# A change to a kernel

A Trainium2 kernel in raw Bass. Each change is traced through the code before it is run; then its result is given, and at the end why.

## The inputs

From the reference program:

~~~python
kernel_name = 'mk_recurrent_d1_jaxref_r4_7fabcd'
_drawn_inputs = setup_inputs
def setup_inputs(seed: int=0):
    np.random.seed(seed)
    _w = jnp.asarray
    def _L0_attn_setup():
        import jax, jax.numpy as jnp
        import numpy as np
        B, S, D = (4, 512, 256)
        SCALE = 1.0 / np.sqrt(D)
        key = jax.random.key(seed)
        k1, k2, k3 = jax.random.split(key, 3)
        x = jax.random.normal(k1, (B, S, D), dtype=jnp.float32)
        bound = 1.0 / np.sqrt(D)
        W_qk = jax.random.uniform(k2, (D, D), minval=-bound, maxval=bound, dtype=jnp.float32)
        W_v = jax.random.uniform(k3, (D, D), minval=-bound, maxval=bound, dtype=jnp.float32)
        alibi_slope = jnp.full((1,), 0.5, dtype=jnp.float32)
        return {'x': x, 'W_qk': W_qk, 'W_v': W_v, 'alibi_slope': alibi_slope}
    _L0_attn_in = _L0_attn_setup()
    def _L0_ffn_setup():
        import math
        import jax, jax.numpy as jnp
        import numpy as np
        B, S, D, F, E = (8, 512, 256, 1024, 8)
        CAPACITY_FACTOR = 1.0
        key = jax.random.key(seed)
        k1, k2, k3, k4 = jax.random.split(key, 4)
        x = jax.random.normal(k1, (B, S, D), dtype=jnp.float32)
        Wr = jax.random.normal(k2, (D, E), dtype=jnp.float32) * (1.0 / math.sqrt(D))
        W1 = jax.random.normal(k3, (E, D, F), dtype=jnp.float32) * (1.0 / math.sqrt(D))
        W2 = jax.random.normal(k4, (E, F, D), dtype=jnp.float32) * (1.0 / math.sqrt(F))
        return {'x': x, 'Wr': Wr, 'W1': W1, 'W2': W2}
    _L0_ffn_in = _L0_ffn_setup()
    _d = {'L0_attn_x': _L0_attn_in['x'], 'L0_attn_W_qk': _L0_attn_in['W_qk'], 'L0_attn_W_v': _L0_attn_in['W_v'], 'L0_attn_alibi_slope': _L0_attn_in['alibi_slope'], 'L0_ffn_Wr': _L0_ffn_in['Wr'], 'L0_ffn_W1': _L0_ffn_in['W1'], 'L0_ffn_W2': _L0_ffn_in['W2']}
    _x0 = _d['L0_attn_x']
    _d['L0_attn_x'] = jax.random.normal(jax.random.fold_in(jax.random.key(seed), 1), (2, 2048, 256), dtype=_x0.dtype)
    del _x0
    return _d
def setup_inputs(seed=0):
    import zlib
    import numpy as np
    out = dict(_drawn_inputs(seed))
    spreads = {}
    factors = {'L0_attn_W_qk': 3.262}
    for name, (base, spread) in spreads.items():
        noise = np.random.default_rng([zlib.crc32(name.encode()), seed]).standard_normal(out[name].shape)
        drawn = base * np.exp(spread * noise) if base else spread * noise
        out[name] = jnp.asarray(drawn.astype(out[name].dtype))
    for name, factor in factors.items():
        out[name] = (out[name] * factor).astype(out[name].dtype)
    return out
~~~

## The kernel

This version passes the check below. Parts that the changes do not touch are left out, as marked.

~~~python
from contextlib import ExitStack
import concourse.bass as bass
from concourse import mybir
P = 128
B, S, D = 2, 2048, 256
E, F = 8, 1024
T = B * S
CAP = T // E
KD = D // P
NT = S // P
TILES = B * NT
GT = 4
GTOK = GT * P
NG = NT // GT
GROUPS = B * NG
NF = F // P
SJ = CAP // P
ROW = D + 8
# ... lines 19 to 22 left out
PIECES = WCOLS // PIECE
X_UP = 2.0 ** 2
ACC_DOWN = 2.0 ** -8 / X_UP
W_TOP = 14
E_TOP = 4
UNDO = 2.0 ** 8
SM_SCALE = 2.0 ** -4
P_UP = 2.0 ** 14
VCOLS = D + 2
EPS = 1e-5
HALVED = 6
PICK, SPLIT, QRY, VAL = -2, -1, 0, KD
RANK = HALVED
UNITS = HALVED + 1
LATE = GROUPS - 1
REST = TILES - GT
HB = 4
NX = 3
# ... lines 41 to 44 left out
F16 = mybir.dt.float16
I32 = mybir.dt.int32
# ... lines 47 to 62 left out
def layer_kernel(nc, x, w_qk, w_v, slope, w_r, w_e, out, slots, rows, tops, gates):
    with ExitStack() as ctx:
        def sb(name, shape, dt=F32):
            return ctx.enter_context(nc.sbuf_tensor(name, shape, dt))
        def sem(name):
            return ctx.enter_context(nc.semaphore(name))
# ... lines 69 to 75 stand in the diff
        wqk_h = sb("wqk_h", [P, KD, D], F16)
        wqk_l = sb("wqk_l", [P, KD, D], F16)
        wvr_h = sb("wvr_h", [P, KD, D + E], F16)
        wvr_l = sb("wvr_l", [P, KD, D + E], F16)
# ... lines 80 to 82 left out
        small_exp = sb("small_exp", [P, 3])
        small_up = sb("small_up", [P, 3])
        small_dn = sb("small_dn", [P, 3])
        score_mul = sb("score_mul", [P, 1])
        bias_mul = sb("bias_mul", [P, 1])
        value_mul = sb("value_mul", [P, 1])
        logit_mul = sb("logit_mul", [P, 1])
        empty = sb("empty", [P, ROW])
        xg = [sb(f"xg{k}", [P, GT, D]) for k in range(2)]
        so = [sb(f"so{k}", [P, GT, D]) for k in range(2)]
        xn = sb("xn", [P, GT, D])
# ... lines 94 to 96 left out
        halves = [xnr[k][:, :, 0:D].bitcast(F16) for k in range(NX)]
        xn_h = [halves[k][:, :, 0:D] for k in range(NX)]
        xn_l = [halves[k][:, :, D:2 * D] for k in range(NX)]
        note = [xnr[k][:, :, D:ROW] for k in range(NX)]
        stats = sb("stats", [P, GT, 6])
        mv = [sb(f"mv{k}", [P, GT, 2]) for k in range(2)]
        var = [sb(f"var{k}", [P, GT]) for k in range(2)]
        power = sb("power", [P, GT])
        rec = sb("rec", [P, GT])
        sq = sb("sq", [P, GT])
        sqv = sb("sqv", [P, GT])
        newton = sb("newton", [P, GT])
        rstd = [sb(f"rstd{k}", [P, GT]) for k in range(2)]
        xT = sb("xT", [P, NG + 1, GT, 2 * KD, P], F16)
# ... lines 111 to 162 left out
        hid_h = sb("hid_h", [P, HB, CAP], F16)
        hid_l = sb("hid_l", [P, HB, CAP], F16)
        gate = sb("gate", [P, SJ, D])
# ... lines 166 to 176 stand in the diff
        small_in = sem("small_in")
        slope_in = sem("slope_in")
# ... lines 179 to 182 left out
        slots_out = [sem(f"slots_out{k}") for k in range(NX)]
# ... lines 184 to 188 left out
        xT_in = [sem(f"xT_in{k}") for k in range(NX)]
# ... lines 190 to 193 left out
        consts_made = sem("consts_made")
        small_maxed = sem("small_maxed")
        small_turned = sem("small_turned")
# ... lines 197 to 203 stand in the diff
        values_ready = sem("values_ready")
        ready = sem("ready")
        bias_raw = sem("bias_raw")
        pool_step = sem("pool_step")
        dve_step = sem("dve_step")
        var_made = sem("var_made")
# ... lines 210 to 217 stand in the diff
        aux_read = sem("aux_read")
# ... lines 219 to 225 stand in the diff
        prob_set = sem("prob_set")
        slot_made = sem("slot_made")
# ... lines 228 to 319 left out
        def share(tiles, t, c):
            at = [q for q in range(2 * PIECES) if tiles[q] == t]
# ... lines 322 to 332 stand in the diff
            eng.sem_inc(passed, 1)
        @block.sync
        def _(sp):
            sp.dma_start(wsmall[:, 0], w_qk.rearrange("(k p) n -> p k n", p=P)).then_inc(small_in, 16)
            sp.dma_start(wsmall[:, 2, :, 0:E], w_r.rearrange("(k p) n -> p k n", p=P)).then_inc(small_in, 16)
            sp.dma_start(slope_c[:, :], slope.rearrange("(o n) -> o n", o=1).partition_broadcast(P)
                         ).then_inc(slope_in, 16)
# ... lines 340 to 344 left out
            def turn(g):
                at = key_slot(g // NG, g % NG)
# ... lines 347 to 354 stand in the diff
                sp.dma_start(out_g[g], xg[k][:, :, :]).then_inc(out_first[k], 16)
# ... lines 356 to 364 stand in the diff
            def group_s(g):
                sp.wait_ge(s_made, g * GT + GT)
                sp.dma_start(rows_g[g][:, :, D:2 * D], so[g % 2][:, :, :]).then_inc(rows_s[g % 2], 16)
# ... lines 368 to 377 left out
                sp.dma_start(wraw[k][:, :, :], w_k[e]).then_inc(w_in[k], 16)
            sp.wait_ge(small_in, 48)
# ... lines 380 to 389 stand in the diff
                    if g:
                        group_s(g - 1)
# ... lines 392 to 402 left out
                if t == FIRST_ROWS:
                    for k in range(NX):
                        sp.wait_ge(slots_out[k], len(range(k, GROUPS, NX)) * GT * 16)
# ... lines 406 to 414 left out
            for e in range(E):
                if e + 3 < E:
                    next_weights(e + 3)
# ... lines 418 to 424 stand in the diff
                if j < 2:
                    sp.wait_ge(mixed_pool, j + 1)
                else:
                    sp.wait_ge(mixed_dve, j - 1)
                sp.dma_start(out_g[LATE][:, j, :], last_s[:, j, :]).then_inc(out_last, 16)
            sp.wait_ge(out_last, GT * 16)
        @block.gpsimd
        def _(pool):
            g_ = nc.gpsimd
            count = [0]
            def step(ins):
                count[0] += 1
                ins.then_inc(pool_step, 1)
            def settle():
                pool.wait_ge(pool_step, count[0])
            step(g_.memset(empty[:, :], 0.0))
            settle()
            g_.memset(empty[:, D + TCOL:D + TCOL + 1], NOWHERE).then_inc(consts_made, 1)
            step(g_.memset(ident[:, :], 0.0))
            step(g_.memset(ones[:, :], 1.0))
            step(g_.memset(power[:, :], -0.5))
# ... lines 446 to 453 stand in the diff
                    allow_small_or_imprecise_dtypes=True).then_inc(consts_made, 1)
            g_.iota(taken[:, :], pattern=[[CAP, E]], base=0, channel_multiplier=0,
                    allow_small_or_imprecise_dtypes=True).then_inc(consts_made, 1)
            g_.iota(token[:, :], pattern=[[P, GT]], base=0, channel_multiplier=1,
                    allow_small_or_imprecise_dtypes=True).then_inc(consts_made, 1)
            for k in range(NX):
                g_.memset(note[k], 0.0).then_inc(consts_made, 1)
# ... lines 461 to 485 stand in the diff
                last.then_inc(xn_made, 1)
            def route(g):
                pool.wait_ge(aux_read, unit_no(g, RANK) + 1)
                step(g_.tensor_tensor(place[:, :, :], counts[:, 0:GT, :],
                                      taken[:, :].unsqueeze(1).to_broadcast([P, GT, E]), ALU.add))
# ... lines 491 to 500 left out
                step(g_.tensor_scalar(far[:, :], slot[:, :], -NOWHERE, None, ALU.add))
                step(g_.tensor_tensor(room[:, :], slot[:, :], limit[:, :], ALU.subtract))
                settle()
                step(g_.tensor_scalar(keep[:, :], room[:, :], 0.0, None, ALU.is_lt))
                settle()
# ... lines 506 to 521 stand in the diff
            pool.sem_inc(put_over, 1)
            for g in range(GROUPS):
                k = g % NX
# ... lines 525 to 531 stand in the diff
                settle()
                step(g_.tensor_scalar(token[:, :], token[:, :], float(GTOK), None, ALU.add))
# ... lines 534 to 566 left out
            def expert(e, k):
                for j in range(SJ):
# ... lines 569 to 571 left out
                    g_.tensor_tensor(b[:, D:2 * D], gate[:, j, :], b[:, D:2 * D], ALU.mult).then_inc(gated, 1)
# ... lines 573 to 594 left out
            for j in range(2):
                pool.wait_ge(s_made, REST + j + 1)
                g_.tensor_tensor(last_s[:, j, :], last_s[:, j, :], last_g[:, j, :], ALU.mult).then_inc(last_product, 1)
                pool.wait_ge(last_product, j + 1)
                g_.tensor_tensor(last_s[:, j, :], last_s[:, j, :], last_in[:, j, :], ALU.add).then_inc(mixed_pool, 1)
# ... lines 600 to 602 left out
        def _(dve):
            v = nc.vector
            count = [0]
            def step(ins):
                count[0] += 1
                ins.then_inc(dve_step, 1)
                dve.wait_ge(dve_step, count[0])
            def norm_stats(g, tiles):
                k = g % 2
                if 0 in tiles:
                    dve.wait_ge(x_in[k], (g // 2 + 1) * 16)
                for j in tiles:
                    last = v.bn_stats(stats[:, j, :], xg[k][:, j, :])
                if tiles:
# ... lines 617 to 625 stand in the diff
                v.tensor_scalar(var[g % 2][:, :], mv[g % 2][:, :, 1], EPS, None, ALU.add).then_inc(var_made, 1)
# ... lines 627 to 657 stand in the diff
            v.tensor_reduce(small_max[:, 2:3], wsmall[:, 2, :, 0:E], AX.XY, ALU.max, apply_absolute_value=True
                            ).then_inc(small_maxed, 1)
            def scales(top, exp, up, dn, bits=W_TOP):
                step(v.tensor_scalar(exp, top, 2.0 ** -100, None, ALU.max))
                step(v.tensor_scalar(exp.bitcast(I32), exp.bitcast(I32), 0x7F800000, None, ALU.bitwise_and))
# ... lines 663 to 681 stand in the diff
                dve.wait_ge(small_hi, 1)
                v.scalar_tensor_tensor(wqk_l[:, :, :], wsmall[:, 0], small_up[:, 0:1], wqk_h[:, :, :],
                                       ALU.mult, ALU.subtract).then_inc(ready, 1)
            def value_weights():
# ... lines 686 to 688 left out
                for k in range(KD):
                    dve.wait_ge(small_hi, 3 + k)
                    last = v.scalar_tensor_tensor(wvr_l[:, k, 0:D], tr_ps[k][:, 0:D], small_up[:, 1:2],
                                                  wvr_h[:, k, 0:D], ALU.mult, ALU.subtract)
                last.then_inc(values_ready, 1)
            def unit(g, n):
                if n == SPLIT:
                    split(g)
                    return
                if n == PICK:
                    choose(g)
                    return
                u = unit_no(g, n)
                a, at = aux[u % 2], key_slot(g // NG, g % NG)
                if g == 1 and n < VAL:
                    norm_stats(2, range(2 * n, 2 * n + 2))
                if n < HALVED:
                    dve.wait_ge(hi_made, half_no(g, n) + 1)
                if n < VAL:
                    v.scalar_tensor_tensor(qT_l[g % 2][:, n - QRY, :], a[:, :], ACC_DOWN, qT_h[g % 2][:, n - QRY, :],
                                           ALU.mult, ALU.subtract).then_inc(aux_read, 1)
                    if (g, n) == (1, VAL - 1):
                        norm_var(2)
                elif n < RANK:
                    j = n - VAL
                    v.scalar_tensor_tensor(v_l[:, at, j, :], a[:, 0:D], ACC_DOWN, v_h[:, at, j, 0:D],
                                           ALU.mult, ALU.subtract).then_inc(aux_read, 1)
                else:
                    dve.wait_ge(aux_full, u + 1)
                    v.tensor_copy(counts[:, :, :], a[:, 0:(GT + 1) * E].rearrange("p (j e) -> p j e", e=E)
                                  ).then_inc(aux_read, 1)
# ... lines 720 to 736 left out
            def score(t, c):
                n, w, k = chunk_no(t, c), chunk_blocks(t, c) * P, t % 2
                lo = S - P - t % NT * P + c * GTOK
                dve.wait_ge(score_full, n + 1)
                if (t, c) == (GT, 0):
                    dve.wait_ge(bias_rest, 1)
                last = v.tensor_tensor_reduce(sc[:, k, c * GTOK:c * GTOK + w], score_bank(t, n)[:, 0:w],
                                              bias[:, lo:lo + w], score_mul[:, 0:1], 3e38, ALU.add, ALU.min,
                                              cmin[:, k, c:c + 1])
                last.then_inc(score_read, 1)
                if c == chunks(t) - 1:
                    dve.wait_ge(score_read, n + 1)
                    if c:
                        v.tensor_reduce(rmin[:, k:k + 1], cmin[:, k, 0:c + 1], AX.X, ALU.min
                                        ).then_inc(least_made, 1)
                    else:
                        dve.sem_inc(least_made, 1)
            def low(t, c):
                n, w = chunk_no(t, c), chunk_blocks(t, c) * P
                cols = slice(c * GTOK, c * GTOK + w)
# ... lines 757 to 759 left out
            def finish(t):
# ... lines 761 to 763 left out
                if t >= REST + 2:
# ... lines 765 to 769 left out
                    v.tensor_tensor(last_s[:, j, :], last_s[:, j, :], last_in[:, j, :], ALU.add).then_inc(mixed_dve, 1)
# ... lines 771 to 773 left out
                v.tensor_scalar(so[g % 2][:, t % GT, :], pv_ps[k][:, 0:D], rinv[:, k:k + 1], value_mul[:, 0:1],
                                ALU.mult, ALU.mult).then_inc(s_made, 1)
            def largest(buf, q):
                m, cols = piece(q)
# ... lines 778 to 786 left out
            def scale(e, k):
# ... lines 788 to 796 left out
            def split_low(buf, e, k, q):
                m, cols = piece(q)
                dve.wait_ge(w_hi, e * 2 * PIECES + q + 1)
                v.scalar_tensor_tensor(w_l[k][:, m, cols], buf[:, m, cols], wup[k][:, m:m + 1], w_h[k][:, m, cols],
                                       ALU.mult, ALU.subtract).then_inc(w_lo, 1)
            def take_rows(e):
# ... lines 803 to 807 left out
                v.tensor_scalar(pk[k][:, :], enote[k][:, :, PCOL], ymul[k][:, 0:1], None, ALU.mult)
                v.tensor_scalar(get_idx[k][:, :], enote[k][:, :, TCOL], float(REST * P - 1), None, ALU.min)
                v.tensor_copy(put_idx[k][:, :], enote[k][:, :, TCOL]).then_inc(idx_made, 1)
            def hidden(m, f):
# ... lines 812 to 834 stand in the diff
                for c in steps(t):
                    if c < coming(t) and not ahead_of_low(t, c):
                        score(t + 1, c)
# ... lines 838 to 903 left out
        def _(act):
            a_ = nc.scalar
            act.dma_start(wsmall[:, 1], w_v.rearrange("(k p) n -> p k n", p=P)).then_inc(small_in, 16)
            act.dma_start(xg[0][:, :, :], x_g[0]).then_inc(x_in[0], 16)
            act.wait_ge(small_in, 48)
            act.dma_start(xg[1][:, :, :], x_g[1]).then_inc(x_in[1], 16)
            act.wait_ge(consts_made, 1)
            act.dma_start(slots.rearrange("(k p) r -> p k r", p=P),
                          empty[:, :].unsqueeze(1).to_broadcast([P, T // P, ROW])).then_inc(slots_empty, 16)
            def split(g):
# ... lines 914 to 928 stand in the diff
            def unit(g, n):
                if n == RANK:
                    return
                if n == SPLIT:
                    split(g)
                    return
                u = unit_no(g, n)
                a, at = aux[u % 2], key_slot(g // NG, g % NG)
                act.wait_ge(aux_full, u + 1)
                if n < VAL:
                    a_.activation(qT_h[g % 2][:, n - QRY, :], a[:, :], ACT.Copy, scale=ACC_DOWN).then_inc(hi_made, 1)
                else:
                    if g >= 2 and n == VAL:
                        act.wait_ge(below_made, g - 1)
                    a_.activation(logits[:, g % 2, n - VAL, :], a[:, D:D + E], ACT.Copy, scale=logit_mul[:, 0:1]
                                  ).then_inc(logits_made, 1)
                    a_.activation(v_h[:, at, n - VAL, 0:D], a[:, 0:D], ACT.Copy, scale=ACC_DOWN).then_inc(hi_made, 1)
            def probs(t, cs):
                k = t % 2
                act.wait_ge(least_made, t + 1)
                for c in cs:
                    cols = slice(c * GTOK, c * GTOK + chunk_blocks(t, c) * P)
# ... lines 951 to 957 left out
            def split_high(buf, e, k, q):
                m, cols = piece(q)
                act.wait_ge(w_scaled, e + 1)
                a_.activation(w_h[k][:, m, cols], buf[:, m, cols], ACT.Copy, scale=wup[k][:, m:m + 1]
                              ).then_inc(w_hi, 1)
            def hidden(m, f):
# ... lines 964 to 994 stand in the diff
                for c in steps(t):
                    if c < chunks(t):
# ... lines 997 to 1014 left out
            act.wait_ge(consts_made, 1)
# ... lines 1016 to 1018 left out
            def expert(e):
# ... lines 1020 to 1035 left out
                for j in range(SJ):
                    act.wait_ge(y_full, e * (SJ // 2) + j // 2 + 1)
                    act.wait_ge(done_made, e * SJ + SJ)
                    a_.activation(gate[:, j, :], y_ps[k][j], ACT.Silu, scale=pk[k][:, j:j + 1]).then_inc(gate_made, 1)
# ... lines 1040 to 1044 left out
        def _(pe):
            def product(ps, a_h, a_l, b_h, b_l, first, last, shared=False):
                pe.matmul(ps, a_h, b_h, start=first, stop=False, skip_group_check=shared)
                pe.matmul(ps, a_h, b_l, start=False, stop=False, skip_group_check=shared)
                return pe.matmul(ps, a_l, b_h, start=False, stop=last, skip_group_check=shared)
            def unit(g, n):
                if n < QRY:
                    return
                u = unit_no(g, n)
                a, at = aux[u % 2], key_slot(g // NG, g % NG)
                if u >= 2:
# ... lines 1056 to 1072 stand in the diff
                    j = n - VAL
                    for d in range(KD):
                        last = product(a[:, 0:D + E], xT[:, at, j, d, :], xT[:, at, j, KD + d, :],
                                       wvr_h[:, d, :], wvr_l[:, d, :], d == 0, d == KD - 1)
                else:
                    pe.wait_ge(chosen_made, g + 1)
                    pe.matmul(a[:, 0:GT * E], before[:, :], chosen[:, :, :], start=True, stop=False,
                              skip_group_check=True)
                    for j in range(GT - 1):
                        pe.matmul(a[:, (j + 1) * E:GT * E], ones[:, :],
                                  chosen[:, j:j + 1, :].to_broadcast([P, GT - 1 - j, E]),
                                  start=False, stop=False, skip_group_check=True)
                    for j in range(GT):
                        last = pe.matmul(a[:, GT * E:GT * E + E], ones[:, :], chosen[:, j, :], start=False,
                                         stop=j == GT - 1, skip_group_check=True)
                last.then_inc(aux_full, 1)
            def score(t, c):
                n, m, w, g = chunk_no(t, c), chunk_blocks(t, c), chunk_blocks(t, c) * P, t // GT
                at = key_slot(t // NT, c)
                if c == 0 and t % GT == 0:
                    pe.wait_ge(aux_read, unit_no(g, VAL - 1) + 1)
                if n >= 2:
                    pe.wait_ge(score_read, n - 1)
                rows_ = slice(t % GT * P, (t % GT + 1) * P)
                for d in range(KD):
                    last = product(score_bank(t, n)[:, 0:w], qT_h[g % 2][:, d, rows_], qT_l[g % 2][:, d, rows_],
                                   xT[:, at, 0:m, d, :], xT[:, at, 0:m, KD + d, :], d == 0, d == KD - 1)
                last.then_inc(score_full, 1)
# ... lines 1101 to 1109 left out
            def values(t, c):
                n, at = chunk_no(t, c), key_slot(t // NT, c)
                pe.wait_ge(pT_lo, n + 1)
                if c == chunks(t) - 1:
                    pe.wait_ge(aux_read, unit_no(t // GT, VAL + t % GT) + 1)
# ... lines 1115 to 1126 left out
            def up(e, f, k, first=False):
# ... lines 1128 to 1132 left out
                for d in range(KD):
                    cols = slice(d * F + f * P, d * F + (f + 1) * P)
# ... lines 1135 to 1137 left out
            def down(e, f, k, tiles=range(SJ)):
# ... lines 1139 to 1142 left out
                cols = slice(f * D, (f + 1) * D)
# ... lines 1144 to 1149 left out
            def warm_up(n):
                for _ in range(n):
                    pe.matmul(sc_ps[0][:, :], ones[:, :], before[:, :].unsqueeze(1).to_broadcast([P, 4, P]),
# ... lines 1153 to 1166 stand in the diff
                for j in range(KD):
                    last = pe.transpose(tr_ps[k][:, j * P:(j + 1) * P], wsmall[:, 1, j, k * P:(k + 1) * P], ident[:, :])
                last.then_inc(wv_turned, 1)
            pe.wait_ge(small_maxed, 1)
            pe.transpose(small_turn, small_max[:, :], ident[:, :]).then_inc(small_turned, 1)
# ... lines 1172 to 1189 stand in the diff
                for c in steps(t):
                    if c < coming(t):
                        score(t + 1, c)
# ... lines 1193 to 1206 left out
            def expert(e):
                k, o, more = e % 2, 1 - e % 2, e + 1 < E
                for f in range(NF):
# ... lines 1210 to 1220 left out
                    if more and e and f == 1:
                        pe.wait_ge(w_repeated, e)
                        pe.wait_ge(w_scaled, e + 1)
                        pe.transpose(w_back, wrep[:, :], ident[0:2, 0:2]).then_inc(w_told, 1)
                    if e + 2 < E and f == NF - 1:
# ... lines 1226 to 1228 left out
                        pe.transpose(w_turn, wmax[:, :], ident[:, :]).then_inc(w_turned, 1)
# ... lines 1230 to 1266 left out
~~~

## The check

Each version is built for the chip and then run in the instruction-level simulator with its race detector on. The run must end, and the outputs must be finite and agree with the reference within bounds. A version can fail by a data race, a semaphore race, a deadlock, NaN or inf, wrong values, a read of memory that it has not written, or a refusal by the build. The simulator fills memory that was never written with NaN and refuses most reads of bytes that still belong to an earlier tile. The race detector takes semaphore waits and drains, with what follows from them, as order. Queue order serves between TensorE's matmuls and transposes, except in the row-tile case below; on another engine it does not order a compute instruction's write after an earlier compute instruction's read, whatever the distance. It also counts as data races, when nothing orders them, two engines on one PSUM bank and 32-partition quadrant, reads included; two matmuls from different row tiles of one tiling mode into one bank and quadrant; and two Pool instructions in which different Q7 cores both read or both write the same 16 partitions, the cores being counted from each operand's start partition. A wait on an engine's compute instruction covers its earlier compute instructions. Most reads of SBUF or PSUM bytes last written under another tensor's name are refused, padding included.

## Change 1, to the kernel above

~~~diff
--- before.py
+++ after.py
@@ -69,7 +69,6 @@
         ident = sb("ident", [P, P])
         before = sb("before", [P, P], F16)
         ones = sb("ones", [P, P], F16)
-        ident_h = sb("ident_h", [P, P], F16)
         ranks = sb("ranks", [P, GT, E])
         bias = sb("bias", [P, S])
         slope_c = sb("slope_c", [P, 1])
@@ -166,11 +165,15 @@
         wall = gate.rearrange("p j d -> p (j d)")[:, 0:2 * P]
         back = [[backs[:, j, :] for j in range(SJ)],
                 [xg[j // 2].rearrange("p g d -> p (g d)")[:, j % 2 * 2 * D:(j % 2 + 1) * 2 * D] for j in range(SJ)]]
-        warm = sb("warm", [P, 4])
+        warm = sb("warm", [P, 5])
+        root = sb("root", [P, GT])
+        seed = [sb(f"seed{k}", [P, GT]) for k in range(2)]
+        seed_sq = sb("seed_sq", [P, GT])
+        seed_sqv = sb("seed_sqv", [P, GT])
         bank = [ctx.enter_context(nc.psum_tensor(f"bank{k}", [P, 512], F32)) for k in range(8)]
         sc_ps, tr_ps, pv_ps, aux = bank[0:2], bank[2:4], bank[4:6], bank[6:8]
         small_turn, small_back = bank[1][0:3, 0:P], bank[6][:, 0:3]
-        x_ps = [pv_ps[h][:, :].bitcast(F16) for h in range(2)]
+        x_ps = pv_ps
         w_turn, w_back = aux[0][0:2, 0:P], aux[1][:, 0:2]
         y_ps = [[bank[2 + 2 * k + j // 2][:, j % 2 * D:(j % 2 + 1) * D] for j in range(SJ)] for k in range(2)]
         x_in = [sem(f"x_in{k}") for k in range(2)]
@@ -197,7 +200,7 @@
         small_repeated = sem("small_repeated")
         small_spread = sem("small_spread")
         wv_turned = sem("wv_turned")
-        bias_made = sem("bias_made")
+        bias_scaled = sem("bias_scaled")
         masked = sem("masked")
         small_scaled = sem("small_scaled")
         small_hi = sem("small_hi")
@@ -210,8 +213,13 @@
         rstd_made = sem("rstd_made")
         xn_made = sem("xn_made")
         x_turned = sem("x_turned")
-        xT_front = sem("xT_front")
-        xT_rear = sem("xT_rear")
+        root_made = sem("root_made")
+        seed_made = sem("seed_made")
+        mean_made = sem("mean_made")
+        square_made = sem("square_made")
+        xT_hi = sem("xT_hi")
+        xT_lo = sem("xT_lo")
+        rows_back = [sem(f"rows_back{k}") for k in range(2)]
         xn_hi = sem("xn_hi")
         xn_lo = sem("xn_lo")
         aux_full = sem("aux_full")
@@ -219,7 +227,6 @@
         hi_made = sem("hi_made")
         logits_made = sem("logits_made")
         bias_rest = sem("bias_rest")
-        xn_rest = sem("xn_rest")
         below_made = sem("below_made")
         lexp_made = sem("lexp_made")
         chosen_made = sem("chosen_made")
@@ -322,11 +329,16 @@
             return [at[k] for k in part(len(at), t, c)]
         def piece(q):
             return q // PIECES, slice(q % PIECES * PIECE, (q % PIECES + 1) * PIECE)
-        def parts(g):
-            step = {0: 1, 1: 2}.get(g, GT)
-            return [slice(j, j + step) for j in range(0, GT, step)]
-        def parts_to(g, j):
-            return {0: j + 1, 1: GT + 1 + j // 2}.get(g, GT + 1 + g)
+        def var_to(g):
+            return 1 if g == 0 else g + 2
+        def tile_rows(g, h):
+            return xT[:, g, 2 * h:2 * h + 2, 0:KD, :], xT[:, g, 2 * h:2 * h + 2, KD:2 * KD, :]
+        def turned_tiles(h):
+            return x_ps[h][:, :].rearrange("p (j k t) -> p j k t", j=2, k=KD)
+        def made_to(g):
+            return g * GT + GT if g < 2 else GT + GT + g - 1
+        def rows_to(g):
+            return g - 1
         def turned_to(g):
             return ((g - 2) // NX + 1) * GT * 16
         def apart(eng):
@@ -347,8 +359,13 @@
                 if g > NG:
                     sp.wait_ge(score_full, chunk_no(NT, 0))
                 for j in range(GT):
-                    sp.wait_ge(xn_lo, parts_to(g, j))
+                    sp.wait_ge(xn_lo, rows_to(g))
                     sp.dma_start_transpose(xT[:, at, j, :, :], halves[g % NX][:, j, :]).then_inc(xT_in[g % NX], 16)
+            def rows_of(g):
+                sp.wait_ge(xT_lo, 2 * g + 2)
+                for j in range(GT):
+                    sp.dma_start_transpose(halves[g][:, j, :].rearrange("p (b d) -> p b d", d=P),
+                                           xT[:, g, j, :, :].rearrange("p b t -> p (b t)")).then_inc(rows_back[g], 16)
             def group_out(g):
                 k, n = g % 2, (g // 2 + 1) * 16
                 sp.wait_ge(x_in[k], n)
@@ -356,9 +373,7 @@
                 sp.dma_start(rows_g[g][:, :, 0:D], xg[k][:, :, :]).then_inc(rows_x[k], 16)
             def group_in(g):
                 k, n = g % 2, (g // 2 + 1) * 16
-                sp.wait_ge(xn_made, parts_to(g, GT - 1))
-                if g == 1:
-                    sp.wait_ge(xn_rest, 1)
+                sp.wait_ge(xn_made, made_to(g))
                 sp.wait_ge(out_first[k], n)
                 sp.wait_ge(rows_x[k], n)
                 sp.dma_start(xg[k][:, :, :], x_g[g + 2]).then_inc(x_in[k], 16)
@@ -380,10 +395,13 @@
             group_out(0)
             group_in(0)
             sp.dma_start(raw[:, :, :], w_k[0]).then_inc(w_in[1], 16)
+            rows_of(0)
             for t in range(REST):
                 g = t // GT
                 if t % GT == 0 and g + 1 < LATE and g + 1 != NG + 1:
                     group_out(g + 1)
+                if t == 1:
+                    rows_of(1)
                 if t % GT == 1:
                     if g + 1 <= NG:
                         group_in(g + 1)
@@ -418,7 +436,7 @@
                 if e + 2 < E:
                     next_rows(e + 2)
                 if e == E - 2:
-                    sp.wait_ge(xn_lo, parts_to(LATE, GT - 1))
+                    sp.wait_ge(xn_lo, rows_to(LATE))
                     sp.dma_start(last_in[:, :, :], x_g[LATE]).then_inc(last_x, 16)
                 gates_out(e)
             for j in range(GT):
@@ -446,8 +464,6 @@
             settle()
             g_.affine_select(out=ident[:, :], in_=ident[:, :], compare_op=ALU.not_equal, fill=1.0, base=0,
                              pattern=[[-1, P]], channel_multiplier=1).then_inc(consts_made, 1)
-            g_.affine_select(out=ident_h[:, :], in_=ones[:, :], compare_op=ALU.is_equal, fill=0.0, base=0,
-                             pattern=[[-1, P]], channel_multiplier=1).then_inc(consts_made, 1)
             g_.affine_select(out=before[:, :], in_=ones[:, :], compare_op=ALU.is_gt, fill=0.0, base=0,
                              pattern=[[1, P]], channel_multiplier=-1).then_inc(consts_made, 1)
             g_.iota(ranks[:, :, :], pattern=[[0, GT], [-1, E]], base=E, channel_multiplier=0,
@@ -461,25 +477,29 @@
             g_.memset(v_h[:, :, :, D:D + 1], 1.0).then_inc(consts_made, 1)
             g_.iota(bias[:, :], pattern=[[1, S]], base=P - S, channel_multiplier=-1,
                     allow_small_or_imprecise_dtypes=True).then_inc(bias_raw, 1)
-            def inverse(g):
+            def refined(g, near):
                 k = g % 2
-                pool.wait_ge(var_made, g + 1)
-                if g:
-                    pool.wait_ge(rstd_made, g)
-                step(g_.tensor_tensor(rec[:, :], var[k][:, :], power[:, :], ALU.pow))
-                settle()
-                step(g_.tensor_tensor(sq[:, :], rec[:, :], rec[:, :], ALU.mult))
+                step(g_.tensor_tensor(sq[:, :], near[:, :], near[:, :], ALU.mult))
                 settle()
                 step(g_.tensor_tensor(sqv[:, :], sq[:, :], var[k][:, :], ALU.mult))
                 settle()
                 step(g_.tensor_scalar(newton[:, :], sqv[:, :], -0.5, 1.5, ALU.mult, ALU.add))
                 settle()
-                g_.tensor_tensor(rstd[k][:, :], newton[:, :], rec[:, :], ALU.mult).then_inc(rstd_made, 1)
+                g_.tensor_tensor(rstd[k][:, :], newton[:, :], near[:, :], ALU.mult).then_inc(rstd_made, 1)
+            def inverse(g):
+                pool.wait_ge(var_made, var_to(g))
+                pool.wait_ge(rstd_made, g)
+                step(g_.tensor_tensor(rec[:, :], var[g % 2][:, :], power[:, :], ALU.pow))
+                settle()
+                refined(g, rec)
             def slope_bias(cols):
                 return g_.tensor_scalar(bias[:, cols], bias[:, cols], bias_mul[:, 0:1], 1.0, ALU.mult, ALU.mult)
             def normed(g):
                 pool.wait_ge(rstd_made, g + 1)
-                pool.wait_ge(xn_lo, parts_to(g - 1, GT - 1))
+                if g == 2:
+                    pool.wait_ge(x_turned, 4)
+                else:
+                    pool.wait_ge(xn_lo, rows_to(g - 1))
                 for j in range(GT):
                     last = g_.tensor_scalar(xn[:, j, :], xg[g % 2][:, j, :], mv[g % 2][:, j, 0:1],
                                             rstd[g % 2][:, j:j + 1], ALU.subtract, ALU.mult)
@@ -506,16 +526,14 @@
                 step(g_.tensor_tensor(kept[:, :], far[:, :], keep[:, :], ALU.mult))
                 settle()
                 g_.tensor_scalar(slot_idx[g % NX][:, :], kept[:, :], NOWHERE, None, ALU.add).then_inc(slot_made, 1)
-            inverse(0)
-            pool.wait_ge(bias_made, 1)
+            pool.wait_ge(bias_scaled, 1)
+            step(slope_bias(slice(S - GTOK, S)))
+            settle()
             g_.affine_select(out=bias[:, S - P:S], in_=bias[:, S - P:S], compare_op=ALU.is_ge, fill=-3e38,
                              base=0, pattern=[[-1, P]], channel_multiplier=1).then_inc(masked, 1)
-            inverse(1)
-            pool.wait_ge(rstd_made, 2)
-            pool.wait_ge(xn_lo, parts_to(0, GT - 1))
-            g_.tensor_scalar(xn[:, GT - 1, :], xg[1][:, GT - 1, :], mv[1][:, GT - 1, 0:1], rstd[1][:, GT - 1:GT],
-                             ALU.subtract, ALU.mult).then_inc(xn_rest, 1)
-            pool.wait_ge(xn_lo, parts_to(1, GT - 1))
+            pool.wait_ge(seed_made, 1)
+            refined(1, seed[1])
+            pool.wait_ge(xT_lo, 4)
             slope_bias(slice(0, S - GTOK)).then_inc(bias_rest, 1)
             pool.sem_inc(gate_made, 2 * SJ)
             pool.sem_inc(done_made, SJ)
@@ -525,7 +543,10 @@
                 for n in ([g + 2] if g < NG else [NG + 2, NG + 3] if g == NG else []):
                     inverse(n)
                     normed(n)
-                pool.wait_ge(xn_lo, parts_to(g, GT - 1))
+                if g < 2:
+                    pool.wait_ge(rows_back[g], GT * 16)
+                else:
+                    pool.wait_ge(xn_lo, rows_to(g))
                 if g >= NX:
                     pool.wait_ge(slots_out[k], g // NX * GT * 16)
                 step(g_.tensor_copy(note[k][:, :, TCOL], token[:, :]))
@@ -617,9 +638,7 @@
                     step(last)
             def norm_var(g):
                 if g >= 2:
-                    dve.wait_ge(xn_made, parts_to(g - 2, GT - 1))
-                    if g == 3:
-                        dve.wait_ge(xn_rest, 1)
+                    dve.wait_ge(xn_made, made_to(g - 2))
                 for j in range(GT):
                     last = v.bn_aggr(mv[g % 2][:, j, :], stats[:, j, :])
                 step(last)
@@ -627,31 +646,22 @@
             def normed(g, j):
                 dve.wait_ge(rstd_made, g + 1)
                 if g:
-                    dve.wait_ge(xn_hi, parts_to(g - 1, GT - 1))
-                k = g % 2
-                last = v.tensor_scalar(xn[:, j, :], xg[k][:, j, :], mv[k][:, j, 0:1], rstd[k][:, j:j + 1],
-                                       ALU.subtract, ALU.mult)
-                if g == 0 or j:
-                    last.then_inc(xn_made, 1)
+                    dve.wait_ge(x_turned, j // 2 + 1)
+                v.tensor_scalar(xn[:, j, :], xg[g][:, j, :], mv[g][:, j, 0:1], rstd[g][:, j:j + 1],
+                                ALU.subtract, ALU.mult).then_inc(xn_made, 1)
             def split(g):
                 k = g % NX
                 if g >= NX:
                     dve.wait_ge(slots_out[k], g // NX * GT * 16)
-                    if g - NX < 2:
-                        dve.wait_ge(x_turned, (g - NX) * 2 + 2)
-                    else:
+                    if g - NX >= 2:
                         dve.wait_ge(xT_in[k], turned_to(g - NX))
-                for j in parts(g):
-                    if g == 1 and j.start:
-                        dve.wait_ge(masked, 1)
-                        score(0, 0)
-                    dve.wait_ge(xn_hi, parts_to(g, j.start))
-                    v.scalar_tensor_tensor(xn_l[k][:, j, :], xn[:, j, :], X_UP, xn_h[k][:, j, :],
-                                           ALU.mult, ALU.subtract).then_inc(xn_lo, 1)
-            def rear(g):
-                dve.wait_ge(x_turned, 2 * g + 2)
-                v.tensor_copy(xT[:, g, 2:4, :, :].rearrange("p j k t -> p (j k t)"), x_ps[1][:, :]
-                              ).then_inc(xT_rear, 1)
+                dve.wait_ge(xn_hi, rows_to(g))
+                v.scalar_tensor_tensor(xn_l[k][:, :, :], xn[:, :, :], X_UP, xn_h[k][:, :, :],
+                                       ALU.mult, ALU.subtract).then_inc(xn_lo, 1)
+            def turned_low(g, h):
+                dve.wait_ge(xT_hi, 2 * g + h + 1)
+                hi, lo = tile_rows(g, h)
+                v.scalar_tensor_tensor(lo, turned_tiles(h), X_UP, hi, ALU.mult, ALU.subtract).then_inc(xT_lo, 1)
             dve.wait_ge(small_in, 48)
             v.tensor_reduce(small_max[:, 0:1], wsmall[:, 0], AX.XY, ALU.max, apply_absolute_value=True)
             v.tensor_reduce(small_max[:, 1:2], wsmall[:, 1], AX.XY, ALU.max, apply_absolute_value=True)
@@ -663,19 +673,32 @@
                 step(v.tensor_scalar(up.bitcast(I32), exp.bitcast(I32), float((2 * 127 + bits) << 23), -1.0,
                                      ALU.subtract, ALU.mult))
                 step(v.tensor_scalar(dn.bitcast(I32), exp.bitcast(I32), float(bits << 23), None, ALU.subtract))
+            def started(ins):
+                count[0] += 1
+                ins.then_inc(dve_step, 1)
+                return count[0]
             norm_stats(0, range(GT))
             norm_var(0)
-            dve.wait_ge(consts_made, 8 + NX)
+            dve.wait_ge(consts_made, 7 + NX)
             dve.wait_ge(small_turned, 1)
             step(v.tensor_reduce(small_row[:, :], small_turn, AX.X, ALU.max))
             v.tensor_copy(small_rep[:, :], small_row[:, 0:1].to_broadcast([3, P])).then_inc(small_repeated, 1)
-            norm_stats(1, range(1))
+            dve.wait_ge(root_made, 1)
+            step(v.reciprocal(seed[0][:, :], root[:, :]))
+            near = started(v.scalar_tensor_tensor(seed_sq[:, :], seed[0][:, :], -0.5, seed[0][:, :], ALU.mult, ALU.mult))
             dve.wait_ge(small_spread, 1)
-            scales(small_back, small_exp[:, :], small_up[:, :], small_dn[:, :])
-            dve.wait_ge(slope_in, 16)
-            v.tensor_scalar(bias_mul[:, :], small_up[:, 0:1], slope_c[:, 0:1], X_UP / (SM_SCALE * UNDO),
-                            ALU.mult, ALU.mult).then_inc(small_scaled, 1)
-            norm_stats(1, range(1, 2))
+            top = started(v.tensor_scalar(small_exp[:, :], small_back, 2.0 ** -100, None, ALU.max))
+            dve.wait_ge(dve_step, near)
+            near = started(v.tensor_tensor(seed_sqv[:, :], seed_sq[:, :], var[0][:, :], ALU.mult))
+            dve.wait_ge(dve_step, top)
+            top = started(v.tensor_scalar(small_exp.bitcast(I32)[:, :], small_exp.bitcast(I32)[:, :], 0x7F800000, None,
+                                          ALU.bitwise_and))
+            dve.wait_ge(dve_step, near)
+            v.scalar_tensor_tensor(rstd[0][:, :], seed_sqv[:, :], 1.5, seed[0][:, :], ALU.add, ALU.mult
+                                   ).then_inc(rstd_made, 1)
+            dve.wait_ge(dve_step, top)
+            v.tensor_scalar(small_up.bitcast(I32)[:, :], small_exp.bitcast(I32)[:, :],
+                            float((2 * 127 + W_TOP) << 23), -1.0, ALU.subtract, ALU.mult).then_inc(small_scaled, 1)
             for j in range(GT):
                 normed(0, j)
             def query_weights():
@@ -812,23 +835,38 @@
                 dve.wait_ge(h_hi, m + 1)
                 v.scalar_tensor_tensor(hid_l[:, f % HB, :], sc_ps[f % 2][:, :], 0.0, hid_h[:, f % HB, :],
                                        ALU.max, ALU.subtract).then_inc(h_lo, 1)
-            split(0)
             query_weights()
-            rear(0)
-            norm_stats(1, range(2, GT))
-            norm_var(1)
+            turned_low(0, 0)
+            turned_low(0, 1)
+            dve.wait_ge(small_scaled, 1)
+            dve.wait_ge(slope_in, 16)
+            v.tensor_scalar(bias_mul[:, :], small_up[:, 0:1], slope_c[:, 0:1], X_UP / (SM_SCALE * UNDO),
+                            ALU.mult, ALU.mult).then_inc(bias_scaled, 1)
+            norm_stats(1, range(2))
+            for j in range(2):
+                last = v.bn_aggr(mv[1][:, j, :], stats[:, j, :])
+            step(last)
+            v.tensor_scalar(var[1][:, 0:2], mv[1][:, 0:2, 1], EPS, None, ALU.add).then_inc(var_made, 1)
+            dve.wait_ge(square_made, GT - 2)
+            v.tensor_scalar(var[1][:, 2:GT], mv[1][:, 2:GT, 1], 1.0 / D, EPS, ALU.mult, ALU.add).then_inc(var_made, 1)
+            step(v.tensor_scalar(small_dn.bitcast(I32)[:, :], small_exp.bitcast(I32)[:, :], float(W_TOP << 23), None,
+                                 ALU.subtract))
             v.tensor_scalar(score_mul[:, :], small_dn[:, 0:1], -SM_SCALE * UNDO / X_UP, None, ALU.mult)
             v.tensor_scalar(value_mul[:, :], small_dn[:, 1:2], UNDO, None, ALU.mult)
             step(v.tensor_scalar(logit_mul[:, :], small_dn[:, 2:3], 1.0 / X_UP, None, ALU.mult))
             value_weights()
+            dve.wait_ge(root_made, 2)
+            v.reciprocal(seed[1][:, :], root[:, :]).then_inc(seed_made, 1)
             unit(0, QRY)
+            for j in range(GT):
+                normed(1, j)
             unit(0, QRY + 1)
-            for j in range(GT - 1):
-                normed(1, j)
-            split(1)
             unit(0, VAL)
+            turned_low(1, 0)
+            dve.wait_ge(masked, 1)
+            score(0, 0)
             unit(0, VAL + 1)
-            rear(1)
+            turned_low(1, 1)
             for n in range(VAL + 2, RANK):
                 unit(0, n)
             def tile(t):
@@ -914,15 +952,10 @@
                 k = g % NX
                 if g >= NX:
                     act.wait_ge(slots_out[k], g // NX * GT * 16)
-                    if g - NX < 2:
-                        act.wait_ge(x_turned, (g - NX) * 2 + 2)
-                    else:
+                    if g - NX >= 2:
                         act.wait_ge(xT_in[k], turned_to(g - NX))
-                for j in parts(g):
-                    act.wait_ge(xn_made, parts_to(g, j.start))
-                    if g == 1 and j.stop == GT:
-                        act.wait_ge(xn_rest, 1)
-                    a_.activation(xn_h[k][:, j, :], xn[:, j, :], ACT.Copy, scale=X_UP).then_inc(xn_hi, 1)
+                act.wait_ge(xn_made, made_to(g))
+                a_.activation(xn_h[k][:, :, :], xn[:, :, :], ACT.Copy, scale=X_UP).then_inc(xn_hi, 1)
             def chance(g):
                 act.wait_ge(below_made, g + 1)
                 a_.activation(lexp[:, :, :], below[:, :, :], ACT.Exp).then_inc(lexp_made, 1)
@@ -964,31 +997,47 @@
                 act.wait_ge(h_full, m + 1)
                 a_.activation(hid_h[:, f % HB, :], sc_ps[f % 2][:, :], ACT.Relu).then_inc(h_hi, 1)
             def small_highs():
-                front(0)
                 a_.activation(wvr_h[:, :, D:D + E], wsmall[:, 2, :, 0:E], ACT.Copy, scale=small_up[:, 2:3]
                               ).then_inc(small_hi, 1)
                 for k in range(KD):
                     act.wait_ge(wv_turned, k + 1)
                     a_.activation(wvr_h[:, k, 0:D], tr_ps[k][:, 0:D], ACT.Copy, scale=small_up[:, 1:2]
                                   ).then_inc(small_hi, 1)
-            def front(g):
-                act.wait_ge(x_turned, 2 * g + 1)
-                a_.activation(xT[:, g, 0:2, :, :].rearrange("p j k t -> p (j k t)"), x_ps[0][:, :], ACT.Copy
-                              ).then_inc(xT_front, 1)
+            def turned_high(g, h):
+                act.wait_ge(x_turned, 2 * g + h + 1)
+                hi, _ = tile_rows(g, h)
+                a_.activation(hi, turned_tiles(h), ACT.Copy, scale=X_UP).then_inc(xT_hi, 1)
+            def roots(g):
+                act.wait_ge(var_made, var_to(g))
+                a_.activation(root[:, :], var[g][:, :], ACT.Sqrt).then_inc(root_made, 1)
+            def mean(j):
+                act.wait_ge(x_in[1], 16)
+                a_.activation(so[0][:, j, :], xg[1][:, j, :], ACT.Copy, scale=1.0 / D, accum_out=mv[1][:, j, 0:1]
+                              ).then_inc(mean_made, 1)
+            def square(j):
+                act.wait_ge(mean_made, j - 1)
+                a_.activation(so[1][:, j, :], xg[1][:, j, :], ACT.Square, bias=mv[1][:, j, 0:1], scale=-1.0,
+                              accum_out=mv[1][:, j, 1:2]).then_inc(square_made, 1)
+            a_.activation(warm[:, 4:5], empty[:, 0:1], ACT.Sqrt)
+            roots(0)
+            mean(2)
+            square(2)
             act.wait_ge(small_scaled, 1)
             a_.activation(wqk_h[:, :, :], wsmall[:, 0], ACT.Copy, scale=small_up[:, 0:1]).then_inc(small_hi, 1)
-            split(0)
-            act.wait_ge(bias_raw, 1)
-            a_.activation(bias[:, S - GTOK:S], bias[:, S - GTOK:S], ACT.Copy, scale=bias_mul[:, 0:1]
-                          ).then_inc(bias_made, 1)
+            mean(3)
+            turned_high(0, 0)
+            turned_high(0, 1)
+            square(3)
             small_highs()
+            roots(1)
             unit(0, QRY)
             unit(0, QRY + 1)
+            a_.activation(warm[:, 4:5], empty[:, 0:1], ACT.Exp)
             unit(0, VAL)
-            split(1)
+            turned_high(1, 0)
             unit(0, VAL + 1)
+            turned_high(1, 1)
             probs(0, range(1))
-            front(1)
             for n in range(VAL + 2, RANK):
                 unit(0, n)
             def tile(t):
@@ -1056,17 +1105,19 @@
                     pe.wait_ge(aux_read, u - 1)
                 if n == (VAL if g == LATE else QRY):
                     if g < 2:
-                        pe.wait_ge(xT_front, g + 1)
-                        pe.wait_ge(xT_rear, g + 1)
+                        pe.wait_ge(xT_lo, 2 * g + 2 if g else 1)
                     else:
                         pe.wait_ge(xT_in[g % NX], turned_to(g))
                     if g == 0:
                         pe.wait_ge(ready, 1)
                 if n < VAL:
                     cols = slice((n - QRY) * P, (n - QRY + 1) * P)
-                    for d in range(KD):
-                        last = product(a[:, :], wqk_h[:, d, cols], wqk_l[:, d, cols],
-                                       xT[:, at, :, d, :], xT[:, at, :, KD + d, :], d == 0, d == KD - 1)
+                    for j in [slice(0, 2), slice(2, GT)] if g == 0 else [slice(0, GT)]:
+                        if g == 0 and j.start:
+                            pe.wait_ge(xT_lo, 2)
+                        for d in range(KD):
+                            last = product(a[:, j.start * P:j.stop * P], wqk_h[:, d, cols], wqk_l[:, d, cols],
+                                           xT[:, at, j, d, :], xT[:, at, j, KD + d, :], d == 0, d == KD - 1, True)
                 elif n < RANK:
                     if u == VAL:
                         pe.wait_ge(values_ready, 1)
@@ -1153,14 +1204,14 @@
                               start=True, stop=True)
             def turn_x(g, h):
                 if g:
-                    pe.wait_ge(xT_rear if h else xT_front, 1)
-                for j in range(2 * h, 2 * h + 2):
-                    pe.wait_ge(xn_lo, parts_to(g, j))
-                    for b in range(2 * KD):
-                        at = (j % 2 * 2 * KD + b) * P
-                        last = pe.transpose(x_ps[h][:, at:at + P], halves[g][:, j, b * P:(b + 1) * P], ident_h[:, :])
+                    pe.wait_ge(xT_lo, h + 1)
+                for j in range(2):
+                    pe.wait_ge(xn_made, g * GT + 2 * h + j + 1)
+                    for d in range(KD):
+                        at = (j * KD + d) * P
+                        last = pe.transpose(x_ps[h][:, at:at + P], xn[:, 2 * h + j, d * P:(d + 1) * P], ident[:, :])
                 last.then_inc(x_turned, 1)
-            pe.wait_ge(consts_made, 8 + NX)
+            pe.wait_ge(consts_made, 7 + NX)
             warm_up(8)
             pe.wait_ge(small_in, 48)
             for k in range(KD):
@@ -1172,18 +1223,17 @@
             warm_up(2)
             pe.wait_ge(small_repeated, 1)
             pe.transpose(small_back, small_rep[:, :], ident[0:3, 0:3]).then_inc(small_spread, 1)
-            warm_up(6)
-            pe.wait_ge(xn_made, 1)
-            warm_up(4)
+            warm_up(3)
             turn_x(0, 0)
             turn_x(0, 1)
+            warm_up(4)
             unit(0, QRY)
             unit(0, QRY + 1)
             unit(0, VAL)
-            score(0, 0)
-            unit(0, VAL + 1)
             turn_x(1, 0)
             turn_x(1, 1)
+            unit(0, VAL + 1)
+            score(0, 0)
             unit(0, VAL + 2)
             unit(0, VAL + 3)
             def tile(t):
~~~

### Trace

1. The hunks in order.
 - `ident_h` is dropped. `warm` grows to 5 columns, and `root`, `seed`, `seed_sq`, `seed_sqv` are new.
 - `x_ps` is now banks 4 and 5 as fp32. `bias_made` becomes `bias_scaled`, `xT_front`/`xT_rear` become `xT_hi`/`xT_lo`, and `xn_rest` goes. New semaphores are `root_made`, `seed_made`, `mean_made`, `square_made` and `rows_back`.
 - `parts`/`parts_to` are replaced by `var_to`, `made_to`, `rows_to`, `tile_rows` and `turned_tiles`.
 - SP: `rows_of(0)` and `rows_of(1)` transpose `xT` back into `halves`.
 - Pool: one constant fewer, `refined`, `slope_bias` on the last 512 columns, and changed waits in `normed` and the slot loop.
 - DVE: interleaved seed and scale chains, `turned_low`, half of group 1's statistics.
 - ACT: `turned_high`, `roots`, `mean`, `square`. The scaling of `bias` goes, together with `act.wait_ge(bias_raw, 1)`.
 - PE: fp32 transposes of `xn`, split query products for group 0, new order.

2. Constants count. `consts_made` comes from empty 1, ident 2, before 3, ranks 4, taken 5, token 6, notes 9, the ones column of `v_h` 10. The waits ask for `7 + NX` = 10, so the removal of `ident_h` is matched.

3. Does the fp32 turn fit its banks? `x_ps[h]` takes 2 tiles x 2 blocks x 128 = 512 fp32 columns, exactly one 2 KiB bank. ACT reads after `x_turned` 2g+h+1, DVE reads after `xT_hi` 2g+h+1, and `turn_x(1, h)` waits `xT_lo` h+1. ACT and DVE never share the bank unordered, and the next PE write follows both.

4. Is `xn` overwritten early? `turn_x(0,0)` reads tiles 0 and 1 and posts `x_turned` 1; `normed(1, 0..1)` waits 1 and `normed(1, 2..3)` waits 2. Pool's `normed(2)` waits `x_turned` 4, which needs `xn_made` 8. `made_to` gives 4, 8, 9, 10, matching eight DVE increments then one per Pool group. `rows_to(2)` is 1, the first `xn_lo` posted by `split(2)`; `normed(3)` waits that 1. Closed.

5. Seed chain. `var[0]` is written with `var_made` 1, ACT's `roots(0)` waits it and posts `root_made` 1, and DVE waits that before the reciprocal. So `seed_sqv` reading `var[0]` is ordered through ACT. `near` and `top` are separate `dve_step` values, each waited before its consumer. The arithmetic is (1.5 - 0.5 s² var)·s, one Newton step. `root` is rewritten only after `var_made` 3, which DVE posts after its first read.

6. Group 1 statistics. ACT writes `mv[1][:, 2:4]`, DVE `mv[1][:, 0:2]`: disjoint. `square(2)` waits `mean_made` 1, `square(3)` waits 2, and DVE waits `square_made` 2 before reading. Sum of squares times 1/D plus EPS is the variance. The scratch in `so` is overwritten later by DVE, after that same wait. The refill of `xg[1]` waits `xn_made` 8, behind these reads.

7. Rows back. `rows_of(g)` waits `xT_lo` 2g+2; the source is [128, 4·128] and the destination [128, 4, 128], the inverse of `turn`. Both are on SP, so one transposing stream, which keeps the rule of the Trainium skill's DMA page that two transposing streams must not be in flight together. Pool waits `rows_back[g]` 64 = 4·16 before the scatter, and `split(3)` waits `slots_out[0]`, so the old `x_turned` wait is not missed. `turn(5)` waits `xn_lo` 4, behind `split(3)` and `split(4)`, hence behind both rows-back reads.

8. Group 0 query products. The second slice starts with `start=True` on the same bank. It clears bits, not data, and columns 0-255 are already complete. PE order and `xT_lo` 1 then 2 cover the operands.

9. Deadlock check on the prelude. ACT's `square(3)` stands behind `turned_high(0,1)`, which needs only PE and the DVE normalisation. DVE's `square_made` wait stands after `turned_low(0,1)`. ACT's `roots(1)` needs `var_made` 3, posted before `value_weights`. DVE `score(0,0)` needs PE `score(0,0)`, itself behind `unit(0, VAL + 1)` with `aux_read` 2, already posted. No cycle appears.

10. `bias`. Who orders the first scaling after the fill? The fill is Pool's `g_.iota(bias[:, :], ...).then_inc(bias_raw, 1)`. Before the change ACT waited `bias_raw` 1, scaled columns 1536-2047, and posted `bias_made`, which Pool waited. Now Pool itself runs `pool.wait_ge(bias_scaled, 1)` and `step(slope_bias(slice(S - GTOK, S)))`, reading and rewriting bytes the iota wrote. The `settle()` comes only after that instruction.

11. Could `bias_scaled` carry the order? DVE posts it after waits on `consts_made` 10, `small_turned`, `root_made`, `small_spread`, `xT_hi` and so on. The Pool instruction posting `consts_made` 10 is the memset of `v_h`, directly before the iota in program order; a wait on it covers only earlier instructions. PE and ACT likewise depend on Pool through `consts_made` alone. Pool does no `settle()` between iota and `slope_bias`, since `inverse(0)` with its settles was removed. No printed line waits `bias_raw` any more. The left-out lines in `value_weights` come after the `bias_scaled` increment, so cannot help.

12. Does Pool queue order suffice? The same cores own the same partitions, so the clause on different Q7 cores is not what applies. The detector takes waits and drains as order and, between compute instructions, grants queue order to TensorE's matmuls and transposes only; the Pool code elsewhere settles between each dependent pair, such as `sq` then `sqv`. The iota write and the scaling's read and write of columns 1536-2047 therefore have nothing between them. In time the iota is long finished, so values would be right; the missing order is the fault.

13. Weighing. The counts, banks and cross-engine chains close. Unproven but lesser points are `small_exp.bitcast(I32)[:, :]` taken on a tensor rather than an access pattern, and the 32-byte alignment of `halves` as a transpose destination, whose base is not printed. The fault met first is the unordered pair on `bias` on Pool, present on every schedule. The forecast is a report of a data race there.

Verdict before the run: it fails with a data race (chance of passing: 24 in 100).

### Result

The version failed with a data race.

~~~text
RaceCondition: Single-core race (core 0)
READ(bias) without proper synchronization with prior op WRITE(bias) which is Pool instruction #20, but this READ is only synchronized with Pool instructions through #19.
Prior Instruction I-277 :  PL Iota out=[dt.float32@bias_set:[[2048, 128], [1, 2048]]] pattern=[[1, 2048]] base=-1920 channel_multiplier=-1  update:S[bias_raw]++1
Current Instruction I-279 :  PL TensorScalarPtr wait:S[bias_scaled]>=1 out=[dt.float32@bias_set+1536:[[2048, 128], [1, 512]]] in=[dt.float32@bias_set+1536:[[2048, 128], [1, 512]], dt.float32@bias_mul_set:[[1, 128], [1, 1]], 1] op0=AluOpType.mult reverse0=False op1=AluOpType.mult reverse1=False apply_transpose=False is_tensor_scalar_addr=False is_scalar_tensor_tensor=False is_tensor_tensor_scan=False negate_second_output=False  update:S[pool_step]++1
~~~

## Trying a fix

Steps 10 to 12 found this fault. Pool instruction #20 is the Iota with `bias_raw`; the READ is the TensorScalarPtr behind `bias_scaled`, synchronized only through #19, likely the `v_h` memset. The repair must put a wait for `bias_raw` 1 on Pool before `slope_bias`.

~~~diff
--- before.py
+++ after.py
@@ -527,4 +527,5 @@
                 settle()
                 g_.tensor_scalar(slot_idx[g % NX][:, :], kept[:, :], NOWHERE, None, ALU.add).then_inc(slot_made, 1)
+            pool.wait_ge(bias_raw, 1)
             pool.wait_ge(bias_scaled, 1)
             step(slope_bias(slice(S - GTOK, S)))
~~~

The iota itself posts `bias_raw`, so the wait orders its write before the scaling, and it also covers the later `slope_bias(slice(0, S - GTOK))`. No count changes and no cycle can arise, since the iota stands earlier on Pool. The risk is a second fault that the first hid: the transposes back into `halves`, the reuse of `so` or `mv`, or a wait lost with the ACT scaling of `bias`. Chance of passing: 66 in 100.

The patched version passed the check.

The run confirms that the `bias_raw` wait removes the reported race and that no second fault shows in this check; it was not run on a chip. The patch supplies the order that the check found missing. The try's "must" is too strict: an iota counted by `step` with a `settle()` after it, or a wait for `bias_raw` 1 on DVE before it posts `bias_scaled`, would give the same order. It gives up no part of the change, and no other printed place needs it.

## Why change 1 failed

The deciding rule comes from the check: between compute instructions, queue order serves only TensorE's matmuls and transposes (the row-tile case apart), so a Pool compute instruction that reads what an earlier one wrote needs a wait or a drain that reaches the writer. A wait on an engine's compute instruction covers its compute instructions before it, never the one after.

Before change 1, ACT scaled these columns after `act.wait_ge(bias_raw, 1)`, and Pool's mask waited for `bias_made`. The settles in `inverse(0)` covered the iota as well.

On a chip, only the checker objects as far as the Trainium skill goes. Both operands start at partition 0, so each Q7 core reads only partitions it wrote itself. The GPSIMD page says a core starts the next instruction after finishing its share, and puts the stale read at partitions of a different core. Not run on a chip.

The trace in hindsight. The forecast was right, by the right cause. Steps 10 to 12 decided it, with step 11 finding that the wait on `consts_made` 10 stops one instruction short. The counts in step 2 (10), step 4 (4, 8, 9, 10) and step 7 (64) hold when recounted. Step 12's "In time the iota is long finished" is an unmeasured guess, though its same-core point stands on the skill page. Step 11's remark on `value_weights` is safe without its left-out lines, since its call follows the `bias_scaled` increment. The patched version keeps the `small_exp.bitcast(I32)[:, :]` operands and the transposes back into `halves`, so both doubts of step 13 are settled for build and simulator.

To carry over. When a step moves onto the Pool engine that filled its operand, list the waits the old engine held and check that one still covers the fill itself. A semaphore posted by the instruction just before the fill does not cover it.
